# A change to a kernel

A Trainium2 kernel in raw Bass. Each change is traced through the code before it is run; then its result is given, and at the end why.

## The inputs

From the reference program:

~~~python
kernel_name = 'mk_conv_preact_d2_conv_nchw128_r4_5c31e9'
~~~

The reference program's inputs, by name, type and shape:

~~~text
x: float32 [4, 32, 64, 64]
L0_conv_conv_a_w: float32 [16, 32, 3, 3]
L0_conv_conv_a_b: float32 [16]
L0_conv_conv_b_w: float32 [16, 32, 3, 3]
L0_conv_conv_b_b: float32 [16]
L0_conv_bn_a_gamma: float32 [16]
L0_conv_bn_a_beta: float32 [16]
L0_conv_bn_a_mean: float32 [16]
L0_conv_bn_a_var: float32 [16]
L0_conv_bn_b_gamma: float32 [16]
L0_conv_bn_b_beta: float32 [16]
L0_conv_bn_b_mean: float32 [16]
L0_conv_bn_b_var: float32 [16]
L0_conv_att_a_w: float32 [1, 18, 1, 1]
L0_conv_att_a_b: float32 [1]
L0_conv_att_b_w: float32 [1, 18, 1, 1]
L0_conv_att_b_b: float32 [1]
L0_conv_att_bn_a_gamma: float32 [1]
L0_conv_att_bn_a_beta: float32 [1]
L0_conv_att_bn_a_mean: float32 [1]
L0_conv_att_bn_a_var: float32 [1]
L0_conv_att_bn_b_gamma: float32 [1]
L0_conv_att_bn_b_beta: float32 [1]
L0_conv_att_bn_b_mean: float32 [1]
L0_conv_att_bn_b_var: float32 [1]
L0_conv_attn_a_w: float32 [1, 4, 3, 3]
L0_conv_attn_b_w: float32 [1, 4, 3, 3]
L0_conv_scale1: float32 []
L0_conv_scale2: float32 []
L1_conv_offset_w: float32 [18, 32, 3, 3]
L1_conv_offset_b: float32 [18]
L1_conv_mod_w: float32 [9, 32, 3, 3]
L1_conv_mod_b: float32 [9]
L1_conv_weight: float32 [32, 32, 3, 3]
L1_conv_bias: float32 [32]
L1_conv_gamma: float32 [32]
L1_conv_beta: float32 [32]
~~~

## The kernel

This version passes the check below. Parts that the changes do not touch are left out, as marked.

~~~python
import concourse.bass as bass
from concourse import mybir
from contextlib import ExitStack
import itertools
import numpy as np
B, C, H, W = 4, 32, 64, 64
NPIX = H * W
KK = 9
BR = C // 2
P128 = B * C
PAD_T = 2
XR, XC = H + 6, W + 2
AR = H + 2
CH_ROWS = 8
NCH = H // CH_ROWS
HH = H // 2
NQ = HH // CH_ROWS
NT = B * HH
NOFF = 27
NCOL = B * NOFF
ATT_ROWS = KK * B * 2
POS_ROWS = KK * 4
MAP_ROWS = ATT_ROWS + POS_ROWS
IMLEN = H * AR
NATT = B * 2
NPOS = 4
GRP_ROWS = 3 * C
NPART = 3
NXP = NPART * B
SELK = NXP * 2 + 2
KW = KK * C
G3 = 3 * C
GW = KK * G3
ZPIECE = 10
ZLEAD = 6
ZSLOTS = HH + ZLEAD
KEPT = 14
X_ENDS = (0, 2, 4, 6, 7, 8)
BR_EPS, ATT_EPS, GN_EPS, BN_EPS = 1e-3, 1e-5, 1e-5, 1e-5
BANK = 512
CREDIT = 4
V_CB, V_GAMMA, V_BETA, V_MEAN, V_VAR, V_ATTW, V_SCALE, V_DBIAS, V_DGAMMA, V_DBETA = range(10)
A_WGH, A_WGW, A_B, A_GAMMA, A_BETA, A_MEAN, A_VAR = range(7)
def conv_deform_kernel(nc, d, scratch, out):
    f32 = mybir.dt.float32
    bf16 = mybir.dt.bfloat16
    ALU = mybir.AluOpType
    ACT = mybir.ActivationFunctionType
    AX = mybir.AxisListType
    ds = bass.ds
    ctx = ExitStack()
    with ctx:
        def sb(name, shape, dt=f32):
            return ctx.enter_context(nc.sbuf_tensor(name, shape, dt))
        def sem(name):
            return ctx.enter_context(nc.semaphore(name))
        x_sb = sb("x_sb", [P128, NPIX])
        xpad = sb("xpad", [P128, XR, XC])
        vec = sb("vec", [P128, 10])
# ... lines 60 to 75 left out
        hy = sb("hy", [P128, HH * B * KK, 3])
        wzp = sb("wzp", [P128, 2, KW], bf16)
        hx = sb("hx", [P128, 4, KK, W])
        dist = hx[:, :, :, :].rearrange("p a k x -> p a (k x)")
# ... lines 80 to 89 left out
        far_s = sb("far_s", [P128, C])
        zreg = sb("zreg", [P128, ZSLOTS, KW])
        preg = sb("preg", [P128, KK * HH * W], bf16)
        areg = sb("areg", [P128, 2 * B * CH_ROWS * XC])
        wreg = sb("wreg", [P128, NPIX // 2])
        sreg = sb("sreg", [P128, ZSLOTS * P128 // 2])
        w0 = wreg[0:3 * C, 0:3 * C].rearrange("p (x o) -> p x o", x=3)
        def xrep_of(flat):
            return flat[0:3 * C, :].rearrange("p (b n) -> p b n", b=B)
        REP = B * CH_ROWS * XC
        free_p = preg[:, 2 * NPIX:2 * NPIX + 4 * REP].bitcast(f32)
        xrep_homes = (hx[:, :, :, :].rearrange("p a k x -> p (a k x)")[:, 0:REP],
                      zreg[:, :, :].rearrange("p a n -> p (a n)")[:, 0:REP], areg[:, 0:REP])
        xrep = [xrep_of(v) for v in (
            hx[:, :, :, :].rearrange("p a k x -> p (a k x)")[:, 0:REP],
            prod[:, :, :].rearrange("p a n -> p (a n)")[:, 0:REP],
            offs[:, :, :].rearrange("p y n -> p (y n)")[:, 0:REP],
            hy[:, :, :].rearrange("p n r -> p (n r)")[:, 0:REP],
            areg[:, 0:REP], areg[:, REP:2 * REP],
            free_p[:, 0:REP], free_p[:, REP:2 * REP])]
        xrep2 = [xrep_of(v) for v in (xrep_homes[i] for i in (0, 1, 2, 0, 1, 2, 1, 2))]
        REUSES = (None, None, None, 0, 1, 2, 4, 5)
        blkm = wreg[0:GRP_ROWS, KK * P128:(KK + 2) * P128].rearrange("p (s m) -> p s m", s=2)
        mapw = wreg[0:GRP_ROWS, (KK + 2) * P128:(KK + 5) * P128].rearrange("p (x m) -> p x m", x=3)
        tpart = wreg[:, :].bitcast(bf16)
        far_x = wreg[:, 0:6 * P128].rearrange("p (i k m) -> p i k m", i=2, k=3)
        far_z = wreg[:, 6 * P128:6 * P128 + 2 * KW].rearrange("p (i k o) -> p k i o", i=2, k=KK)
        far_p = wreg[:, 6 * P128 + 2 * KW:6 * P128 + 4 * KW].rearrange("p (k i o) -> p k i o", k=KK, i=2)
        offc = sreg[:, 0:2 * BANK].rearrange("p (u n) -> p u n", u=2)
        woff = sreg[0:GRP_ROWS, 2 * BANK:2 * BANK + 3 * C].rearrange("p (x o) -> p x o", x=3)
        xs_sb = sreg[:, 0:ZSLOTS * P128 // 2].bitcast(bf16)
        z_sb = zreg
        zflat = zreg[:, :, :].rearrange("p a n -> p (a n)")
        attrep = zflat[0:GRP_ROWS, 0:AR * AR].rearrange("p (r x) -> p r x", x=AR)
        wz_rep = zflat[:, 2 * AR * AR:2 * AR * AR + KW]
        wz_rest = zflat[:, 2 * AR * AR + KW:2 * AR * AR + 2 * KW]
        wz_parts = zflat[:, 2 * AR * AR + 2 * KW:2 * AR * AR + 3 * KW + KW // 2].bitcast(bf16)\
            .rearrange("p (q n) -> p q n", q=3)
        xparts = zflat[:, ZSLOTS * KW - NPART * ZSLOTS * W:ZSLOTS * KW].bitcast(bf16)\
            .rearrange("p (q n) -> p q n", q=NPART)
        xrest = prod[:, :, :].rearrange("p a n -> p (a n)")[:, HH * B * KK:HH * B * KK + ZPIECE * P128]
        far_tab = zflat[:, NPIX:NPIX + B * KW + 2 * B * P128]
        wz_far = far_tab[:, 0:B * KW].rearrange("p (b n) -> p b n", b=B)
        sel_far = far_tab[0:SELK, B * KW:].bitcast(bf16).rearrange("p (e n) -> p e n", n=P128)
        out_t = zflat[:, 0:NPIX]
        f_sb = preg[:, 0:2 * NPIX].bitcast(f32)
        px = preg[0:SELK, :].rearrange("p (k n) -> p k n", k=KK)
        acc = areg[:, 0:NPIX].rearrange("p (y b o) -> p y b o", y=HH, b=B)
        parts = areg[:, REP:REP + HH * NPART * B * KK // 2].bitcast(bf16)\
            .rearrange("p (y k q b) -> p y k q b", y=HH, k=KK, q=NPART)
        sig = dist[:, 0:2, 0:BANK]
        bstats = dist[:, 0, 0:NCH * 6].rearrange("p (c s) -> p c s", s=6)
        hyt = prod[:, :, :].rearrange("p a n -> p (a n)")[:, 0:HH * B * KK]
        ps = ctx.enter_context(nc.psum_tensor("ps", [P128, 8 * BANK], f32))
        x_loaded = [sem(f"x_loaded{i}") for i in range(len(X_ENDS) - 1)]
        xrep_ready = [sem(f"xrep_ready{c}") for c in range(NCH)]
        xrep_last = [sem(f"xrep_last{c}") for c in range(NCH)]
        zeroed = sem("zeroed")
        w0_loaded = sem("w0_loaded")
        params_loaded = sem("params_loaded")
        map_loaded = sem("map_loaded")
        late_loaded = sem("late_loaded")
        vchain = sem("vchain")
        st_ready = sem("st_ready")
        pool_turns = sem("pool_turns")
        load_turns = sem("load_turns")
        pe_turns = sem("pe_turns")
        warmed = sem("warmed")
        warm_in = sem("warm_in")
        root_in = sem("root_in")
        root_done = sem("root_done")
        x1_ready = sem("x1_ready")
# ... lines 162 to 179 left out
        hx_ready = sem("hx_ready")
        rep2_ready = [sem(f"rep2_ready{c}") for c in range(NCH)]
        rep2_last = [sem(f"rep2_last{c}") for c in range(NCH)]
        cv_ready = sem("cv_ready")
        cv_saved = sem("cv_saved")
        split_low = sem("split_low")
        xparts_low = sem("xparts_low")
        folded = sem("folded")
        far_zeroed = sem("far_zeroed")
        far_loaded = sem("far_loaded")
        off_ready = sem("off_ready")
        off_saved = sem("off_saved")
        parts_ready = sem("parts_ready")
        tp_ready = sem("tp_ready")
        tp_saved = sem("tp_saved")
        px_ready = sem("px_ready")
        mod_ready = sem("mod_ready")
        hya_ready = sem("hya_ready")
        hy_ready = sem("hy_ready")
        quarter_link = sem("quarter_link")
        split = sem("split")
        wz_loaded = sem("wz_loaded")
        wzp_ready = sem("wzp_ready")
        xparts_ready = sem("xparts_ready")
        xparts_stored = sem("xparts_stored")
        xs_loaded = sem("xs_loaded")
        zrow_made = sem("zrow_made")
        zrow_saved = sem("zrow_saved")
        lead_made = sem("lead_made")
        lead_saved = sem("lead_saved")
        dist_made = sem("dist_made")
        dist_ready = sem("dist_ready")
        g_ready = sem("g_ready")
        g_used = sem("g_used")
        acc_ready = sem("acc_ready")
        acc_final = sem("acc_final")
        outt_made = sem("outt_made")
        outt_saved = sem("outt_saved")
        bst_ready = sem("bst_ready")
        bmean_ready = sem("bmean_ready")
        bvar_in = sem("bvar_in")
        bvar_ready = sem("bvar_ready")
        bnc_ready = sem("bnc_ready")
        relu_ready = sem("relu_ready")
        res_ready = sem("res_ready")
        stored = sem("stored")
        reach_in = sem("reach_in")
        reach_t = sem("reach_t")
        reach_col = sem("reach_col")
        reach_row = sem("reach_row")
        reach_read = sem("reach_read")
        reach_ready = sem("reach_ready")
        far_staged = sem("far_staged")
        far_zmade = sem("far_zmade")
        far_zsaved = sem("far_zsaved")
        far_made = sem("far_made")
        far_used = sem("far_used")
        far_turns = sem("far_turns")
        offv = offs[:, :, :].rearrange("p y (b j k) -> p y b j k", b=B, j=3)
        oy_v, ox_v, mod_v = (offv[:, :, :, j, :] for j in range(3))
        def per_tile(ap):
            return ap.rearrange("p (y b k) -> p y b k", y=HH, b=B)
        HALF = W // 2
        ZH = KW // 2
        def dist_ps(bank):
            return ps[:, bank * BANK:(bank + 2) * BANK].rearrange("p (h n) -> p h n", h=2)[:, :, 0:KK * HALF]
        def zt_ps(bank):
            return ps[:, bank * BANK:(bank + 2) * BANK].rearrange("p (h n) -> p h n", h=2)\
                [:, :, KK * HALF:KK * HALF + ZH]
        PAIR_BANKS = (0, 2)
        TAPS = (range(0, BANK // G3), range(BANK // G3, KK))
        def g_ps(u, h):
            at = (4 + 2 * u + h) * BANK
            return ps[:, at:at + len(TAPS[h]) * G3].rearrange("p (k r o) -> p k r o", r=3, o=C)
        tp_ps = ps[0:NPART * B * KK, 4 * BANK:5 * BANK].bitcast(bf16)
        far_ps = [ps[:, (2 + h) * BANK:(2 + h) * BANK + len(TAPS[h]) * 2 * C]
                  .rearrange("p (k i o) -> p k i o", i=2, o=C) for h in range(2)]
        def z_ps(u, bank=6):
            return ps[:, (bank + u) * BANK:(bank + u) * BANK + KW]
        LEAD_BANKS = (0, 0, 2, 2, 0, 0)
        def pair(row):
            return xpad[:, ds(row, 2, step=HH), :]
        def col(i, n=P128):
            return small[0:n, i:i + 1]
        MV, RSTD, BS, BB, MV2, RSTD2, MVB, SQ, MEANB, DB, SC, SH, T0, T1 = \
            0, 2, 3, 4, 5, 7, 8, 10, 11, 12, 14, 15, 16, 17
        ROOT_IN, ROOT_OUT, ROOT_TMP = 40, 44, 48
        PX_DMAS = KK
        NLATE = 3 + B + 4
        NREP = C * 3
        REPLEN = CH_ROWS * XC
        LOADS = [(q * CH_ROWS + (ZLEAD if q else 0), (q + 1) * CH_ROWS + ZLEAD) for q in range(NQ)]
        PIECES = [(q * ZPIECE, min((q + 1) * ZPIECE, ZSLOTS)) for q in range(NQ)]
        NORM1 = NCH // 2 + 1
        block = ctx.enter_context(nc.Block())
        SYNC_ROWS, ACT_ROWS, POOL_ROWS = range(0, 4), range(4, 8), range(8, 12)
        SYNC_ROWS2, ACT_ROWS2, POOL_ROWS2 = range(0, 5), range(5, 7), range(7, 12)
        def replicate(eng, c, rows, homes, done):
            for n in rows:
                b, dy = n // 3, n % 3
                r = c * CH_ROWS + PAD_T - 1 + dy
                eng.dma_start(homes[c][dy * C:(dy + 1) * C, b, :],
                              xpad[b * C:(b + 1) * C, r:r + CH_ROWS, :].rearrange("c r x -> c (r x)"))\
                    .then_inc(done[c], 16)
        def replicate2(eng, c, rows, done=rep2_ready):
            eng.wait_ge(norm2, c + 1)
            if REUSES[c] is not None:
                eng.wait_ge(cv_ready, REUSES[c] + 1)
            replicate(eng, c, rows, xrep2, done)
        FAR = H + 2
        FAR1 = 128
        def far_rows(eng, tile, turn):
            tiles, turns, code = (eng.alloc_register(n) for n in ("far_tiles", "far_turn", "far_code"))
            eng.reg_mov(tiles, 0)
            eng.reg_mov(turns, 0)
            eng.reg_load(code, next_far[0:1, 0:1])
            with eng.While(lambda: eng.snap(code, min_val=0, max_val=NT * FAR1) < NT * FAR1):
                now = eng.snap(code, min_val=0, max_val=NT * FAR1 - 1)
                t = eng.snap(now // FAR1, min_val=0, max_val=NT - 1)
                reach_t = eng.snap(now % FAR1, min_val=1, max_val=FAR)
                y, b = eng.snap(t // B, min_val=0, max_val=HH - 1), eng.snap(t % B, min_val=0, max_val=B - 1)
                tile(b, y, eng.snap(tiles, min_val=0, max_val=NT))
                eng.reg_add(tiles, tiles, 1)
                with eng.Fori(1, reach_t + 1) as e:
                    turn(b, y, e + 1, eng.snap(turns, min_val=0, max_val=NT * FAR))
                    eng.reg_add(turns, turns, 1)
                eng.reg_load(code, next_far[0:1, ds(t + 1, 1)])
        @block.sync
        def _(sync):
            for i, (c0, c1) in enumerate(zip(X_ENDS[:-1], X_ENDS[1:])):
                sync.dma_start(x_sb[:, c0 * BANK:c1 * BANK], d["x"][:, c0 * BANK:c1 * BANK])\
                    .then_inc(x_loaded[i], 16)
            for dy in range(3):
                sync.dma_start(w0[dy * C:(dy + 1) * C, :, :], d["w0"][:, 3 * dy:3 * dy + 3, :])\
                    .then_inc(w0_loaded, 16)
            for i in range(4):
                sync.dma_start(wz_rep[i * C:(i + 1) * C, :], d["wz"]).then_inc(wz_loaded, 16)
            sync.wait_ge(tables_zeroed, 4)
            for dy in range(3):
                for at, n, t0 in ((0, NATT, 0), (NATT, NPOS, ATT_ROWS)):
                    rows = slice(dy * C + at, dy * C + at + n)
                    sync.dma_start(rowm[rows, :], d["rowm"][t0:t0 + n, :]).then_inc(map_loaded, 16)
# ... lines 322 to 338 left out
            def store_parts(q):
                sync.wait_ge(xparts_ready, q + 1)
                sync.wait_ge(xparts_low, q + 1)
                for b in range(B):
                    sync.dma_start(scratch.rearrange("(b q c) f -> b c q f", b=B, q=NPART)
                                   [b, :, :, PIECES[q][0] * P128:PIECES[q][1] * P128],
                                   xparts[b * C:(b + 1) * C, :, PIECES[q][0] * P128:PIECES[q][1] * P128])\
                        .then_inc(xparts_stored, 16)
            def load_piece(b, q):
                f0, f1 = LOADS[q][0] * P128, LOADS[q][1] * P128
                rows = scratch.rearrange("(b r) f -> b r f", b=B)[ds(b, 1), :, f0:f1]\
                    .rearrange("b r f -> (b r) f")
                sync.dma_start(xs_sb[0:NPART * C, f0:f1], rows).then_inc(xs_loaded, 16)
                sync.dma_start(xs_sb[NPART * C:P128, f0:f1], rows[0:C, :]).then_inc(xs_loaded, 16)
            def regroup_offsets(q0, q1, counted, taps=range(KK)):
                n = 2 * CH_ROWS * W
                g, at = q0 // 2, q0 % 2 * n
                sync.wait_ge(px_ready, 16 * (1 + counted))
                sync.wait_ge(tp_saved, q1 + CREDIT)
                for k in taps:
                    sync.dma_start(px[g * NXP:(g + 1) * NXP, k, at:at + (q1 - q0) * n],
                                   tpart[k * NXP:(k + 1) * NXP, q0 * n:q1 * n]).then_inc(px_ready, 16)
            def rows_for(*chunks):
                for c in chunks:
                    replicate2(sync, c, SYNC_ROWS2)
            rows_for(0, 1, 2, 3)
            store_parts(0)
            rows_for(4, 5)
            store_parts(1)
            rows_for(6, 7)
            regroup_offsets(0, 2, 0)
            store_parts(2)
            sync.wait_ge(off_ready, NCH)
            sync.wait_ge(xparts_stored, 16 * B * (NQ - 1))
            load_piece(0, 0)
            regroup_offsets(2, 3, PX_DMAS)
            store_parts(NQ - 1)
            regroup_offsets(3, 4, 2 * PX_DMAS)
            for q in range(1, NQ):
                sync.wait_ge(xs_loaded, 32 * q)
                if q == NQ - 1:
                    sync.wait_ge(xparts_stored, 16 * B * NQ)
                load_piece(0, q)
            with sync.Fori(1, B) as b:
                for q in range(NQ):
                    sync.wait_ge(zrow_made, b * HH + ((q + 1) * CH_ROWS - HH + 2))
                    sync.sem_inc(load_turns, 1)
                    sync.wait_ge(xs_loaded, b * (32 * NQ) + 32 * q)
                    sync.sem_inc(load_turns, 1)
                    load_piece(b, q)
            sync.wait_ge(far_zeroed, 2)
            for b in range(B):
                sync.dma_start(wz_far[b * C:(b + 1) * C, b, :], d["wz"]).then_inc(far_loaded, 16)
            for h in range(2):
                sync.dma_start(sel_far.rearrange("p (e h) n -> p e h n", h=2)[:, :, h, h * W:(h + 1) * W],
                               d["sel"].bitcast(bf16)[:, 0:B, :].rearrange("p b (g x) -> p (b g) x", g=2))\
                    .then_inc(far_loaded, 16)
            for c in range(NCH):
                sync.wait_ge(res_ready, c + 1)
                sync.dma_start(out[:, c * BANK:(c + 1) * BANK], x_sb[:, c * BANK:(c + 1) * BANK])\
                    .then_inc(stored, 16)
            sync.wait_ge(stored, 16 * NCH)
        @block.gpsimd
        def _(pool):
            pool.memset(xpad[:, :, :], 0.0).then_inc(xpad_zeroed, 1)
            pool.memset(attrep, 0.0).then_inc(attpad_zeroed, 1)
            pool.memset(woff[:, :, :], 0.0).then_inc(zeroed, 1)
            pool.memset(offbc[:, :], 0.0).then_inc(zeroed, 1)
            pool.wait_ge(attpad_zeroed, 1)
            for dy in range(3):
                at = dy * C + NATT
                pool.dma_start(attrep[at:at + NPOS, 1:1 + H, :].rearrange("p r x -> p (r x)"),
                               d["pos"][3 * dy * NPOS:(3 * dy + 1) * NPOS, :]).then_inc(pos_loaded, 16)
            for c in range(NCH):
                pool.wait_ge(norm1, (c + 1) // 2 + 1)
                replicate(pool, c, POOL_ROWS, xrep, xrep_last)
            def split_low_rows(q):
                n = PIECES[q][1] - PIECES[q][0]
                at = PIECES[q][0]
                src = xpad[:, at + HH:at + HH + n, 1:1 + W]
                rest = xrest[:, 0:n * P128].rearrange("p (n g x) -> p g n x", g=2, x=W)[:, 1]
# ... lines 420 to 435 left out
            replicate2(pool, 4, POOL_ROWS2, rep2_last)
            split_low_rows(1)
            replicate2(pool, 5, POOL_ROWS2, rep2_last)
            replicate2(pool, 6, POOL_ROWS2, rep2_last)
            split_low_rows(2)
            replicate2(pool, 7, POOL_ROWS2, rep2_last)
            split_low_rows(3)
            far_row = pool.alloc_register("far_row")
            def far_stage(b, y, row, n):
                pool.wait_ge(far_zmade, n + CREDIT)
                pool.sem_inc(pool_turns, 1)
                for i in range(2):
                    for ky in range(3):
                        for g in range(2):
                            at = y * 2 + (g + ky - 1 + PAD_T) + (row * -1 if i else row)
                            pool.reg_alu(far_row, at + FAR, FAR + PAD_T - 1, ALU.max)
                            pool.reg_alu(far_row, far_row, FAR + PAD_T + H, ALU.min)
                            pool.reg_alu(far_row, far_row, FAR, ALU.subtract)
                            r = pool.snap(far_row, min_val=PAD_T - 1, max_val=PAD_T + H)
                            copy = pool.tensor_copy(far_x[:, i, ky, g * W:(g + 1) * W],
                                                    xpad[:, ds(r, 1), 1:1 + W]
                                                    .rearrange("p a x -> p (a x)"))
                copy.then_inc(far_staged, 1)
            for i in range(NT // 2):
                pool.wait_ge(g_used, 2 * i + 2 + CREDIT)
                for g in range(2):
                    slots = prod[:, i % 2 * 2 + g, :].rearrange("p (a n) -> p a n", a=C // 2)
                    moved = 3 * KK - KEPT
                    pool.tensor_tensor(slots[:, :, 0:2 * moved], slots[:, :, 0:2 * moved], slots[:, :, 2 * KEPT:6 * KK],
                                       ALU.add).then_inc(folded, 1)
            pool.wait_ge(acc_ready, NT)
            pool.memset(far_tab[:, 0:B * KW], 0.0).then_inc(far_zeroed, 1)
            pool.memset(far_tab[:, B * KW:], 0.0).then_inc(far_zeroed, 1)
            pool.wait_ge(reach_ready, 2)
            pool.wait_ge(px_ready, 16 * (1 + 3 * PX_DMAS))
            far_rows(pool, lambda b, y, n: None, far_stage)
        @block.tensor
        def _(pe):
            pe.wait_ge(w0_loaded, 16 * 3)
            def conv_chunk(c, u):
                pe.wait_ge(xrep_ready[c], 16 * (len(SYNC_ROWS) + len(ACT_ROWS)))
                pe.wait_ge(xrep_last[c], 16 * len(POOL_ROWS))
                rows = xrep[c].rearrange("p b (r x) -> p b r x", x=XC)
                for dx in range(3):
                    for b in range(B):
                        mm = pe.matmul(ps[b * C:(b + 1) * C, u * BANK:(u + 1) * BANK], w0[:, dx, :],
                                       rows[:, b, :, dx:dx + W], start=dx == 0, stop=dx == 2,
                                       tile_position=(0, b * C))
                mm.then_inc(conv_ready, 1)
            def att_chunk(c, u):
                pe.wait_ge(f_ready, c + (1 + CREDIT))
                pe.wait_ge(att_saved, 2 * c + (CREDIT - 2))
                if c >= 2:
                    pe.wait_ge(att_shifted, c - 1)
                pe.matmul(ps[0:GRP_ROWS, (2 + u) * BANK:(3 + u) * BANK], attw[:, :],
                          f_sb[:, ds(c * BANK, BANK)], start=True, stop=True).then_inc(att_ready, 1)
            def map_chunk(c, u):
                last = min(c + 2, NCH)
                pe.wait_ge(att_saved, 2 * last + CREDIT)
                pe.wait_ge(att_shifted, last)
                pe.wait_ge(sig_ready, c + (CREDIT - 1))
                for dx in range(3):
                    mm = pe.matmul(ps[:, (4 + u) * BANK:(5 + u) * BANK], mapw[:, dx, :],
                                   attrep[:, c * CH_ROWS + 1:(c + 1) * CH_ROWS + 1, dx:dx + W],
                                   start=dx == 0, stop=dx == 2)
                mm.then_inc(map_ready, 1)
# ... lines 502 to 515 left out
            def keep_clock(n):
                for _ in range(n):
                    pe.matmul(ps[:, 7 * BANK:8 * BANK], mapw[:, 0, :],
                              wreg[0:GRP_ROWS, KK * P128:KK * P128 + BANK], start=True, stop=True)
            pe.wait_ge(late_loaded, 16 * NLATE)
            def distance(b, y, bank=0):
                w = sel[:, ds(b, 1), :].rearrange("p a n -> p (a n)")
                for h in range(2):
                    mm = pe.matmul(dist_ps(bank)[:, h, :], w, px[:, :, ds(y * W + h * HALF, HALF)],
                                   start=True, stop=True)
                mm.then_inc(dist_made, 1)
            def conv2_chunk(c):
                pe.wait_ge(rep2_ready[c], 16 * (len(SYNC_ROWS2) + len(ACT_ROWS2)))
                pe.wait_ge(rep2_last[c], 16 * len(POOL_ROWS2))
                if c >= 2:
                    pe.wait_ge(cv_saved, c - 1)
                rows = xrep2[c].rearrange("p b (r x) -> p b r x", x=XC)
                for dx in range(3):
                    for b in range(B):
                        mm = pe.matmul(ps[b * C:(b + 1) * C, c % 2 * BANK:(c % 2 + 1) * BANK], woff[:, dx, :],
                                       rows[:, b, :, dx:dx + W], start=dx == 0, stop=dx == 2,
                                       tile_position=(0, b * C))
                mm.then_inc(cv_ready, 1)
            def turn_chunk(c):
                pe.wait_ge(cv_saved, c + 1)
                if c >= 2:
                    pe.wait_ge(off_saved, c - 1)
                for i in range(4):
                    mm = pe.transpose(ps[:, (2 + c % 2) * BANK + i * P128:(2 + c % 2) * BANK + (i + 1) * P128],
                                      offc[:, c % 2, i * P128:(i + 1) * P128], identf[:, :])
                mm.then_inc(off_ready, 1)
            def parts_quarter(q):
                pe.wait_ge(parts_ready, q + 1)
                pe.wait_ge(tp_saved, q + CREDIT)
                for i in range(CH_ROWS):
                    mm = pe.transpose(tp_ps[:, i * P128:(i + 1) * P128],
                                      parts[:, ds(q * CH_ROWS + i, 1), :, :, :]
                                      .rearrange("p y k q b -> p (y k q b)"), identh[:, :])
                mm.then_inc(tp_ready, 1)
# ... lines 555 to 563 left out
            turn_chunk(NCH - 1)
            parts_quarter(NQ - 2)
            def keep_clock_short(n):
                for _ in range(n):
                    pe.matmul(ps[:, 5 * BANK:6 * BANK], identh[0:SELK, :], tpart[0:SELK, 0:BANK],
                              start=True, stop=True)
            keep_clock_short(2)
            pe.wait_ge(reach_in, NQ)
            pe.transpose(ps[:, 6 * BANK:6 * BANK + P128], reach[:, :], identf[:, :]).then_inc(reach_t, 1)
            keep_clock_short(5)
            parts_quarter(NQ - 1)
            pe.wait_ge(reach_col, 1)
            pe.matmul(ps[0:1, 7 * BANK:7 * BANK + P128], reach_c[:, 1:2], identf[:, :],
# ... lines 577 to 579 left out
            distance(0, 0, PAIR_BANKS[0])
            pe.wait_ge(reach_read, 1)
            distance(0, 1, PAIR_BANKS[1])
            def z_row(n, u, bank=6):
                for i in range(2):
                    mm = pe.matmul(z_ps(u, bank), xs_sb[:, ds(n * P128, P128)], wzp[:, i, :],
                                   start=i == 0, stop=i == 1)
                return mm
            pe.wait_ge(wzp_ready, 4)
            keep_clock_short(3)
            def sample(out, w, z):
                def tap(g, k):
                    s = slice(g * W, (g + 1) * W)
                    return pe.matmul(out(k)[s], w[s, k, :], z(k)[s], start=True, stop=True,
                                     tile_position=(g * W, g * W))
                low, high = TAPS
                for a, b in zip(low, high):
                    tap(0, a)
                    tap(1, b)
                tap(0, low[-1])
                for a, b in zip(high, low):
                    tap(0, a)
                    tap(1, b)
                return tap(1, low[-1])
            for b in range(B):
                pe.wait_ge(xs_loaded, b * (32 * NQ) + 32)
                pe.wait_ge(zrow_saved, b * HH + CREDIT)
                pe.wait_ge(dist_ready, b * HH + 3)
                for j in range(ZLEAD):
                    if j >= 4:
                        pe.wait_ge(lead_saved, b * ZLEAD + (j - 3))
                    z_row(j, j % 2, LEAD_BANKS[j]).then_inc(lead_made, 1)
                for y in range(0, HH, 2):
                    t = b * HH + y
                    if y % CH_ROWS == 0:
                        q = y // CH_ROWS
                        pe.wait_ge(xs_loaded, (b * NQ + q + 1) * 32)
                        if t == CH_ROWS:
                            pe.wait_ge(px_ready, 16 * (1 + 3 * PX_DMAS))
                    pe.wait_ge(dist_ready, t + 3)
                    pe.wait_ge(zrow_saved, t + CREDIT)
                    if y == 0:
                        pe.wait_ge(lead_saved, (b + 1) * ZLEAD)
                    for u in range(2):
                        distance((t + 2 + u) // HH, (t + 2 + u) % HH, PAIR_BANKS[u])
                    for u in range(2):
                        for h in range(2):
                            for i in range(2):
                                mm = pe.matmul(zt_ps(PAIR_BANKS[u])[:, h, :],
                                               xs_sb[:, (y + u + ZLEAD) * P128:(y + u + ZLEAD + 1) * P128],
                                               wzp[:, i, h * ZH:(h + 1) * ZH], start=i == 0, stop=i == 1)
                        mm.then_inc(zrow_made, 1)
                    pe.wait_ge(hx_ready, t + 3)
                    def tap(u, g, k):
                        s, h = slice(g * W, (g + 1) * W), k // len(TAPS[0])
                        return pe.matmul(g_ps(g, h)[u * W:(u + 1) * W, k - TAPS[h][0], :, :], hx[s, (t + u) % 4, k, :],
                                         z_sb[s, y + u + k // 3:y + u + k // 3 + 3, k * C:(k + 1) * C],
                                         start=True, stop=True, tile_position=(g * W, u * W))
                    for turn in range(2):
                        pe.wait_ge(g_used, t + turn + 3)
                        high, low = TAPS[1 - turn], TAPS[turn]
                        for a, c in itertools.zip_longest(low, high):
                            if a is not None:
                                tap(0, 0, a)
                            if c is not None:
                                tap(1, 1, c)
                            if a is not None:
                                mm = tap(1, 0, a)
                            if c is not None:
                                mm = tap(0, 1, c)
                        mm.then_inc(g_ready, 1)
            def far_tile(b, y, n):
                pe.wait_ge(dist_ready, n + (NT + 3))
                pe.wait_ge(far_loaded, 16 * (B + 2))
                half = pe.snap(y // (HH // 2), min_val=0, max_val=1)
                first = pe.snap((y % (HH // 2)) * 2, min_val=0, max_val=HH - 2)
                for i in range(2):
                    for h in range(2):
                        w = sel_far[:, ds(b * 4 + half * 2 + h, 1), :].rearrange("p a n -> p (a n)")
                        mm = pe.matmul(dist_ps(0)[:, i, :], w, px[:, :, ds(first * W + (h * W + i * HALF), HALF)],
                                       start=h == 0, stop=h == 1)
                mm.then_inc(dist_made, 1)
            def far_turn(b, y, row, n):
                pe.wait_ge(far_staged, n + 1)
                for i in range(2):
                    for ky in range(3):
                        s = slice(ky * 3 * C, (ky + 1) * 3 * C)
                        mm = pe.matmul(z_ps(i)[:, s], far_x[:, i, ky, :],
                                       wz_far[:, ds(b, 1), s], start=True, stop=True)
                mm.then_inc(far_zmade, 1)
# ... lines 670 to 672 left out
                def out(k):
                    h = k // len(TAPS[0])
                    return far_ps[h][:, k - TAPS[h][0], :, :]
                sample(out, hx[:, 0], lambda k: far_z[:, k, :, :]).then_inc(far_made, 1)
            pe.wait_ge(acc_ready, NT)
            pe.wait_ge(zrow_saved, NT + CREDIT)
            pe.wait_ge(px_ready, 16 * (1 + 3 * PX_DMAS))
# ... lines 680 to 696 left out
        def _(act):
# ... lines 698 to 711 left out
            def root(i, n=P128, w=1):
                act.wait_ge(root_in, i + 1)
                act.activation(small[0:n, ROOT_OUT:ROOT_OUT + w], small[0:n, ROOT_IN:ROOT_IN + w],
                               ACT.Sqrt).then_inc(root_done, 1)
# ... lines 716 to 723 left out
            def save_branches(c, u):
                act.wait_ge(conv_ready, c + 1)
                act.activation(f_sb[:, ds(c * BANK, BANK)], ps[:, u * BANK:(u + 1) * BANK],
                               ACT.Identity, bias=col(BB), scale=col(BS)).then_inc(f_ready, 1)
            def sigmoid_map(c, u):
                act.wait_ge(map_ready, c + 1)
                act.wait_ge(sig_used, c + (CREDIT - 1))
                act.activation(sig[:, u, :], ps[:, (4 + u) * BANK:(5 + u) * BANK], ACT.Sigmoid)\
                    .then_inc(sig_ready, 1)
            def shift_att(c, u):
                act.wait_ge(att_ready, c + 1)
                act.activation(attrep[2 * C:2 * C + NATT, c * CH_ROWS:(c + 1) * CH_ROWS, 1:1 + W],
                               ps[2 * C:2 * C + NATT, (2 + u) * BANK:(3 + u) * BANK]
                               .rearrange("p (r x) -> p r x", x=W), ACT.Copy).then_inc(att_shifted, 1)
# ... lines 738 to 754 left out
            def distance(t, bank=0):
                act.activation(hx[:, t % 4, :, :].rearrange("p k (h x) -> p h k x", h=2),
                               dist_ps(bank).rearrange("p h (k x) -> p h k x", k=KK), ACT.Abs)\
                    .then_inc(dist_ready, 1)
            def weights(t):
                act.activation(dist[:, t % 4, :], dist[:, t % 4, :],
                               ACT.Relu, bias=rbias[:, 0:1], scale=-1.0).then_inc(hx_ready, 1)
            def offsets(q):
                rows = ds(q * CH_ROWS, CH_ROWS)
                act.wait_ge(off_saved, 2 * q + 2)
                act.activation(mod_v[:, rows], mod_v[:, rows], ACT.Sigmoid).then_inc(mod_ready, 1)
                for r in range(3):
                    act.activation(per_tile(hy[:, :, r])[:, rows], oy_v[:, rows], ACT.Abs,
                                   bias=rbias[:, r:r + 1]).then_inc(hya_ready, 1)
            def save_parts(q):
                rows = ds(q * CH_ROWS, CH_ROWS)
                act.wait_ge(tp_ready, q + 1)
                act.activation(tpart[0:NPART * B * KK, q * CH_ROWS * P128:(q + 1) * CH_ROWS * P128], tp_ps,
                               ACT.Copy).then_inc(tp_saved, 1)
            def save_conv2(c):
                act.wait_ge(cv_ready, c + 1)
                if c >= 2:
                    act.wait_ge(off_ready, c - 1)
                act.activation(offc[:, c % 2, :], ps[:, c % 2 * BANK:(c % 2 + 1) * BANK],
                               ACT.Identity, bias=offbc[:, :]).then_inc(cv_saved, 1)
            def save_offsets(c):
                act.wait_ge(off_ready, c + 1)
                act.activation(offs[:, 4 * c:4 * c + 4, :].rearrange("p t (b n) -> p t b n", b=B),
                               ps[:, (2 + c % 2) * BANK:(3 + c % 2) * BANK]
                               .rearrange("p (t b r) -> p t b r", t=4, b=B)[:, :, :, 0:NOFF],
                               ACT.Copy).then_inc(off_saved, 1)
            for c in range(3):
                replicate2(act, c, ACT_ROWS2)
            act.wait_ge(late_loaded, 16 * NLATE)
            for c in range(NCH):
                if 3 <= c + 2 < NCH:
                    replicate2(act, c + 2, ACT_ROWS2)
                save_conv2(c)
                if c >= 1:
                    save_offsets(c - 1)
                if c >= 2 and c % 2 == 0:
                    offsets(c // 2 - 1)
                if c in (5, 7):
                    save_parts((c - 5) // 2)
            save_offsets(NCH - 1)
            offsets(NQ - 1)
            save_parts(NQ - 2)
            save_parts(NQ - 1)
            for u in range(2):
                act.wait_ge(dist_made, u + 1)
                distance(u, PAIR_BANKS[u])
            for u in range(2):
                act.wait_ge(dist_ready, u + 2)
                weights(u)
            for b in range(B):
                act.wait_ge(xparts_stored, 16 * B * (NQ - 1))
                for j in range(ZLEAD):
                    act.wait_ge(lead_made, b * ZLEAD + (j + 1))
                    act.activation(z_sb[:, j, :], z_ps(j % 2, LEAD_BANKS[j]), ACT.Copy).then_inc(lead_saved, 1)
                for y in range(0, HH, 2):
                    t = b * HH + y
                    if t == CH_ROWS:
                        act.wait_ge(xparts_stored, 16 * B * NQ)
                    both = ps[:, :].rearrange("p (a h n) -> p a h n", h=2, n=BANK)[:, 0:2, :, :]
                    slot = (t + 2) % 4
                    if t >= 2:
                        act.wait_ge(g_ready, t + 3)
                    act.wait_ge(dist_made, t + 4)
                    act.wait_ge(zrow_made, t + 4)
                    for u in range(2):
                        distance(t + u + 2, PAIR_BANKS[u])
                    act.activation(z_sb[:, y + ZLEAD:y + ZLEAD + 2, :].rearrange("p u (h n) -> p u h n", h=2),
                                   both[:, :, :, KK * HALF:KK * HALF + ZH], ACT.Copy).then_inc(zrow_saved, 2)
                    act.wait_ge(dist_ready, t + 5)
                    act.activation(dist[:, slot:slot + 2, :], dist[:, slot:slot + 2, :],
                                   ACT.Relu, bias=rbias[:, 0:1], scale=-1.0).then_inc(hx_ready, 2)
            def far_tile(b, y, n):
                act.wait_ge(dist_made, n + (NT + 3))
                act.wait_ge(hx_ready, n + (NT + 3))
                distance(0)
                act.wait_ge(dist_ready, n + (NT + 4))
                weights(0)
            def far_turn(b, y, row, n):
                act.wait_ge(far_zmade, n + (1 + CREDIT))
                for i in range(2):
                    save = act.activation(far_z[:, :, i, :],
                                          z_ps(i).rearrange("p (k o) -> p k o", k=KK), ACT.Copy)
                save.then_inc(far_zsaved, 1)
            act.wait_ge(reach_ready, 2)
            far_rows(act, far_tile, far_turn)
            act.activation(warm[:, 5:6], warm[:, 0:1], ACT.Sqrt).then_inc(warmed, 1)
            for c in range(NCH):
                act.wait_ge(outt_made, c + 1)
                act.activation(out_t[:, c * BANK:(c + 1) * BANK], ps[:, (c % 4) * BANK:(c % 4 + 1) * BANK],
                               ACT.Identity, bias=vec[:, V_DBIAS:V_DBIAS + 1]).then_inc(outt_saved, 1)
            root(4)
            act.wait_ge(bnc_ready, 1)
            for c in range(NCH):
                act.activation(out_t[:, c * BANK:(c + 1) * BANK], out_t[:, c * BANK:(c + 1) * BANK],
                               ACT.Relu, bias=col(SH), scale=col(SC)).then_inc(relu_ready, 1)
        @block.vector
        def _(vector):
            links = 0
            roots = 0
            def chain(ins):
                nonlocal links
                links += 1
                ins.then_inc(vchain, 1)
                vector.wait_ge(vchain, links)
            def rstd(dst, var, eps):
                nonlocal roots
                n, w = dst.shape
                v, r, t = (small[0:n, i:i + w] for i in (ROOT_IN, ROOT_OUT, ROOT_TMP))
                vector.tensor_scalar(v, var, eps, None, ALU.add).then_inc(root_in, 1)
                roots += 1
                vector.wait_ge(root_done, roots)
                chain(vector.reciprocal(dst, r))
                chain(vector.tensor_tensor(t, dst, dst, ALU.mult))
                chain(vector.scalar_tensor_tensor(t, t, -0.5, v, ALU.mult, ALU.mult))
                chain(vector.scalar_tensor_tensor(dst, t, 1.5, dst, ALU.add, ALU.mult))
            vector.memset(rowm[:, :], 0.0).then_inc(tables_zeroed, 1)
            vector.memset(attt[:, :, :, :], 0.0).then_inc(tables_zeroed, 1)
            vector.memset(attm[:, :], 0.0).then_inc(tables_zeroed, 1)
            vector.memset(blkm[:, :, :], 0.0).then_inc(tables_zeroed, 1)
# ... lines 879 to 910 left out
            R = GRP_ROWS
# ... lines 912 to 914 left out
            M_ATT, M_GH, M_GW, M_PR, M_ONE = (rowm[:, i:i + 1] for i in range(5))
# ... lines 916 to 948 left out
            def save_att(c, u):
                vector.wait_ge(att_ready, c + 1)
                for dy in range(2):
                    r = c * CH_ROWS + 2 - dy
                    vector.tensor_copy(attrep[dy * C:dy * C + NATT, r:r + CH_ROWS, 1:1 + W],
                                       ps[dy * C:dy * C + NATT, (2 + u) * BANK:(3 + u) * BANK]
                                       .rearrange("p (r x) -> p r x", x=W)).then_inc(att_saved, 1)
# ... lines 956 to 967 left out
            def statistics(c):
                vector.wait_ge(x1_ready, c + 1)
                vector.bn_stats(stats[:, c, :], x_sb[:, c * BANK:(c + 1) * BANK]).then_inc(st_ready, 1)
# ... lines 971 to 986 left out
            def link(ins, q, n):
                ins.then_inc(quarter_link, 1)
                vector.wait_ge(quarter_link, q * links_q + (n + 1))
# ... lines 990 to 1020 left out
            def vertical_weights(q):
                rows = ds(q * CH_ROWS, CH_ROWS)
                vector.wait_ge(mod_ready, q + 1)
                for r in range(3):
                    hyr = per_tile(hy[:, :, r])[:, rows]
                    vector.wait_ge(hya_ready, q * 3 + (r + 1))
                    link(vector.tensor_scalar(hyr, hyr, -1.0, 0.0, ALU.add, ALU.min), q, 3 + r)
                    vector.scalar_tensor_tensor(hyr, hyr, -2.0, mod_v[:, rows], ALU.mult, ALU.mult)\
                        .then_inc(hy_ready, 1)
            vector.wait_ge(norm2, NCH)
            with vector.Fori(0, NQ - 1) as q:
                offsets(q)
                vertical_weights(q)
            offsets(NQ - 1)
            vector.wait_ge(reach_t, 1)
            chain(vector.tensor_reduce(reach_c[:, 0:1], ps[:, 6 * BANK:6 * BANK + P128], AX.X, ALU.max))
# ... lines 1037 to 1040 left out
            vector.tensor_copy(reach_i[:, :], ps[0:1, 7 * BANK:7 * BANK + P128]).then_inc(reach_read, 1)
            vertical_weights(NQ - 1)
            vector.wait_ge(reach_read, 1)
            chain(vector.tensor_copy(far_code[:, 1, 0:NT], reach_i[:, :]))
# ... lines 1045 to 1049 left out
                                       None, ALU.add))
            chain(vector.memset(far_code[:, 1, NT:2 * NT], float(FAR1 * NT)))
            for i in range(7):
                a_, b_ = far_code[:, i % 2, :], far_code[:, 1 - i % 2, :]
                chain(vector.tensor_tensor(b_[:, 0:NT], a_[:, 0:NT], a_[:, 1 << i:NT + (1 << i)], ALU.min))
            vector.tensor_copy(next_far[:, :], far_code[:, 1, 0:NT + 1]).then_inc(reach_ready, 2)
            vector.wait_ge(hy_ready, NQ * 3)
            vector.wait_ge(xparts_low, NQ)
            def weigh(i, turn):
                b, y = i // (HH // 2), i % (HH // 2)
                vector.wait_ge(g_ready, 2 * i + turn + 1 + 3)
                for g in range(2):
                    if turn == 0 and i >= 2:
                        vector.wait_ge(acc_ready, 2 * (i - 2) + g + 1)
                    h = g ^ turn
                    at = ((y + g * (HH // 2)) * B + b) * KK
                    wv = hy[:, at:at + KK, :].rearrange("p k r -> p (k r)").unsqueeze(2).unsqueeze(3)\
                        .to_broadcast([P128, 3 * KK, C // 2, 2])
                    pv = prod[:, i % 2 * 2 + g, :].rearrange("p (a n e) -> p n a e", a=C // 2, e=2)
                    n0, n1 = 3 * TAPS[h][0], 3 * (TAPS[h][-1] + 1)
                    gv = g_ps(g, h).rearrange("p k r (a e) -> p (k r) a e", e=2)
                    mul = vector.tensor_tensor(pv[:, n0:n1], gv, wv[:, n0:n1], ALU.mult)
                mul.then_inc(g_used, 1)
            def add_up(i, g):
                b, y = i // (HH // 2), i % (HH // 2)
                vector.wait_ge(folded, 2 * i + g + 1)
                here = acc[:, y + g * (HH // 2), b, :].rearrange("p (a e) -> p a e", e=2)
                vector.tensor_reduce(here, prod[:, i % 2 * 2 + g, :]
                                     .rearrange("p (a n e) -> p a e n", a=C // 2, e=2)[:, :, :, 0:KEPT],
                                     AX.X, ALU.add).then_inc(acc_ready, 1)
            for i in range(NT // 2):
                weigh(i, 0)
                weigh(i, 1)
                if i > 0:
                    add_up(i - 1, 0)
                    add_up(i - 1, 1)
            for g in range(2):
                add_up(NT // 2 - 1, g)
            def far_tile(b, y, n):
                vector.memset(far_r[:, :], 1.0).then_inc(far_turns, 1)
            def far_turn(b, y, row, n):
                oy = offs[:, ds(y, 1), ds(b * NOFF, KK)].rearrange("p a k -> p (a k)")
                mod = offs[:, ds(y, 1), ds(b * NOFF + 2 * KK, KK)].rearrange("p a k -> p (a k)")
                vector.drain()
                vector.tensor_scalar(far_r[:, :], far_r[:, :], 1.0, None, ALU.add)
                vector.drain()
                for i in range(2):
                    vector.tensor_scalar(far_w[:, :, i], oy, far_r[:, :], 2.0,
                                         ALU.add if i else ALU.subtract, ALU.mult)
                vector.drain()
                vector.tensor_scalar(far_u[:, :, :], far_w[:, :, :], -1.0, -2.0, ALU.mult, ALU.add)
                vector.drain()
                vector.scalar_tensor_tensor(far_w[:, :, :], far_w[:, :, :], -2.0, far_u[:, :, :],
                                            ALU.add, ALU.max)
                vector.drain()
                vector.scalar_tensor_tensor(far_w[:, :, :], far_w[:, :, :], 0.0,
                                            mod.unsqueeze(2).to_broadcast([P128, KK, 2]),
                                            ALU.min, ALU.mult)
                vector.drain()
                vector.wait_ge(far_made, n + 1)
                for h in range(2):
                    k0, k1 = TAPS[h][0], TAPS[h][-1] + 1
                    mul = vector.tensor_tensor(far_p[:, k0:k1], far_ps[h],
                                               far_w[:, k0:k1, :].unsqueeze(3)
# ... lines 1114 to 1122 left out
            vector.wait_ge(reach_ready, 2)
            vector.wait_ge(acc_ready, NT)
            far_rows(vector, far_tile, far_turn)
            vector.drain().then_inc(acc_final, 1)
# ... lines 1127 to 1147 left out
def _lay_out(i):
# ... lines 1149 to 1152 left out
    def bf(v):
        return (np.ascontiguousarray(v, f).view(np.uint32) >> 16).astype(np.uint16)
    d = {"x": a["x"].reshape(P128, NPIX)}
    taps = lambda w: np.ascontiguousarray(w.reshape(w.shape[0], w.shape[1], KK))
    both = lambda n: np.concatenate([L0(n.replace("?", "a")), L0(n.replace("?", "b"))])
# ... lines 1158 to 1163 left out
    d["vec"] = np.tile(np.stack(cols, 1), (B, 1))
    ow, ob = L1("offset_w"), L1("offset_b")
    d["woff"] = taps(np.concatenate([ow[0::2], ow[1::2], L1("mod_w")])).transpose(1, 2, 0)
    d["offb"] = np.tile(np.concatenate([ob[0::2], ob[1::2], L1("mod_b")]), (P128, B))
    d["wz"] = taps(L1("weight")).transpose(1, 2, 0).reshape(C, KW)
    per = [[L0(f"att_{s}_w")[0, BR, 0, 0], L0(f"att_{s}_w")[0, BR + 1, 0, 0], L0(f"att_{s}_b")[0],
            L0(f"att_bn_{s}_gamma")[0], L0(f"att_bn_{s}_beta")[0], L0(f"att_bn_{s}_mean")[0],
            L0(f"att_bn_{s}_var")[0]] for s in "ab"]
    d["attp"] = np.tile(np.array(per, f).T[None], (MAP_ROWS, 1, 1))
    tap = np.concatenate([np.repeat(np.arange(KK), B * 2), np.repeat(np.arange(KK), 4)])
    chan = np.concatenate([np.zeros(ATT_ROWS, int), np.tile([1, 2, 3, 0], KK)])
    attn = np.stack([taps(L0("attn_a_w"))[0], taps(L0("attn_b_w"))[0]])
    d["attt"] = np.stack([attn[:, 0, tap], attn[:, chan, tap]]).transpose(2, 0, 1)
    kind = np.concatenate([np.zeros(ATT_ROWS, int), np.tile([1, 2, 3, 4], KK)])
# ... lines 1178 to 1180 left out
    rb = np.concatenate([np.tile(np.repeat(np.arange(B), 2), KK), np.full(POS_ROWS, -1)])
    rbr = np.concatenate([np.tile([0, 1], KK * B), np.full(POS_ROWS, -1)])
# ... lines 1183 to 1214 left out
def kernel(**inputs):
# ... lines 1216 to 1220 left out
    for name, v in data.items():
        arrays[f"in_{name}"] = v
        aps[name] = nc.dram_tensor(f"in_{name}", v.shape, mybir.dt.from_np(v.dtype),
                                   kind="ExternalInput").ap()
    out = nc.dram_tensor("out", (P128, NPIX), mybir.dt.float32, kind="ExternalOutput").ap()
    scratch = nc.dram_tensor("scratch", (B * NPART * C, ZSLOTS * P128), mybir.dt.bfloat16).ap()
# ... lines 1227 to 1230 left out
~~~

## The check

Each version is built for the chip and then run in the instruction-level simulator with its race detector on. The run must end, and the outputs must be finite and agree with the reference within bounds. A version can fail by a data race, a semaphore race, a deadlock, NaN or inf, wrong values, a read of memory that it has not written, or a refusal by the build. The simulator fills memory that was never written with NaN and refuses most reads of bytes that still belong to an earlier tile.

## Change 1, to the kernel above

~~~diff
--- before.py
+++ after.py
@@ -128,7 +128,7 @@
         xparts = zflat[:, ZSLOTS * KW - NPART * ZSLOTS * W:ZSLOTS * KW].bitcast(bf16)\
             .rearrange("p (q n) -> p q n", q=NPART)
         xrest = prod[:, :, :].rearrange("p a n -> p (a n)")[:, HH * B * KK:HH * B * KK + ZPIECE * P128]
-        far_tab = zflat[:, NPIX:NPIX + B * KW + 2 * B * P128]
+        far_tab = zflat[:, 0:B * KW + 2 * B * P128]
         wz_far = far_tab[:, 0:B * KW].rearrange("p (b n) -> p b n", b=B)
         sel_far = far_tab[0:SELK, B * KW:].bitcast(bf16).rearrange("p (e n) -> p e n", n=P128)
         out_t = zflat[:, 0:NPIX]
@@ -207,6 +207,7 @@
         zrow_saved = sem("zrow_saved")
         lead_made = sem("lead_made")
         lead_saved = sem("lead_saved")
+        lead_low = sem("lead_low")
         dist_made = sem("dist_made")
         dist_ready = sem("dist_ready")
         g_ready = sem("g_ready")
@@ -256,6 +257,7 @@
                   .rearrange("p (k i o) -> p k i o", i=2, o=C) for h in range(2)]
         def z_ps(u, bank=6):
             return ps[:, (bank + u) * BANK:(bank + u) * BANK + KW]
+        DVE_LEADS = 4
         LEAD_BANKS = (0, 0, 2, 2, 0, 0)
         def pair(row):
             return xpad[:, ds(row, 2, step=HH), :]
@@ -288,6 +290,7 @@
             replicate(eng, c, rows, xrep2, done)
         FAR = H + 2
         FAR1 = 128
+        FAR_PIECES = 4
         def far_rows(eng, tile, turn):
             tiles, turns, code = (eng.alloc_register(n) for n in ("far_tiles", "far_turn", "far_code"))
             eng.reg_mov(tiles, 0)
@@ -386,7 +389,7 @@
                     sync.wait_ge(xs_loaded, b * (32 * NQ) + 32 * q)
                     sync.sem_inc(load_turns, 1)
                     load_piece(b, q)
-            sync.wait_ge(far_zeroed, 2)
+            sync.wait_ge(far_zeroed, FAR_PIECES)
             for b in range(B):
                 sync.dma_start(wz_far[b * C:(b + 1) * C, b, :], d["wz"]).then_inc(far_loaded, 16)
             for h in range(2):
@@ -463,9 +466,10 @@
                     moved = 3 * KK - KEPT
                     pool.tensor_tensor(slots[:, :, 0:2 * moved], slots[:, :, 0:2 * moved], slots[:, :, 2 * KEPT:6 * KK],
                                        ALU.add).then_inc(folded, 1)
-            pool.wait_ge(acc_ready, NT)
-            pool.memset(far_tab[:, 0:B * KW], 0.0).then_inc(far_zeroed, 1)
-            pool.memset(far_tab[:, B * KW:], 0.0).then_inc(far_zeroed, 1)
+                piece = i - (NT // 2 - HH // 2 + 6)
+                if 0 <= piece < FAR_PIECES:
+                    n = (B * KW + 2 * B * P128) // FAR_PIECES
+                    pool.memset(far_tab[:, piece * n:(piece + 1) * n], 0.0).then_inc(far_zeroed, 1)
             pool.wait_ge(reach_ready, 2)
             pool.wait_ge(px_ready, 16 * (1 + 3 * PX_DMAS))
             far_rows(pool, lambda b, y, n: None, far_stage)
@@ -607,7 +611,7 @@
                 pe.wait_ge(dist_ready, b * HH + 3)
                 for j in range(ZLEAD):
                     if j >= 4:
-                        pe.wait_ge(lead_saved, b * ZLEAD + (j - 3))
+                        pe.wait_ge(lead_low, b * DVE_LEADS + (j - 3))
                     z_row(j, j % 2, LEAD_BANKS[j]).then_inc(lead_made, 1)
                 for y in range(0, HH, 2):
                     t = b * HH + y
@@ -619,7 +623,8 @@
                     pe.wait_ge(dist_ready, t + 3)
                     pe.wait_ge(zrow_saved, t + CREDIT)
                     if y == 0:
-                        pe.wait_ge(lead_saved, (b + 1) * ZLEAD)
+                        pe.wait_ge(lead_low, (b + 1) * DVE_LEADS)
+                        pe.wait_ge(lead_saved, (b + 1) * (ZLEAD - DVE_LEADS))
                     for u in range(2):
                         distance((t + 2 + u) // HH, (t + 2 + u) % HH, PAIR_BANKS[u])
                     for u in range(2):
@@ -808,7 +813,7 @@
                 weights(u)
             for b in range(B):
                 act.wait_ge(xparts_stored, 16 * B * (NQ - 1))
-                for j in range(ZLEAD):
+                for j in range(DVE_LEADS, ZLEAD):
                     act.wait_ge(lead_made, b * ZLEAD + (j + 1))
                     act.activation(z_sb[:, j, :], z_ps(j % 2, LEAD_BANKS[j]), ACT.Copy).then_inc(lead_saved, 1)
                 for y in range(0, HH, 2):
@@ -845,6 +850,8 @@
             act.activation(warm[:, 5:6], warm[:, 0:1], ACT.Sqrt).then_inc(warmed, 1)
             for c in range(NCH):
                 act.wait_ge(outt_made, c + 1)
+                if c == 0:
+                    act.wait_ge(far_loaded, 16 * (B + 2))
                 act.activation(out_t[:, c * BANK:(c + 1) * BANK], ps[:, (c % 4) * BANK:(c % 4 + 1) * BANK],
                                ACT.Identity, bias=vec[:, V_DBIAS:V_DBIAS + 1]).then_inc(outt_saved, 1)
             root(4)
@@ -1077,9 +1084,16 @@
                 vector.tensor_reduce(here, prod[:, i % 2 * 2 + g, :]
                                      .rearrange("p (a n e) -> p a e n", a=C // 2, e=2)[:, :, :, 0:KEPT],
                                      AX.X, ALU.add).then_inc(acc_ready, 1)
+            def lead_rows(b):
+                for j in range(DVE_LEADS):
+                    vector.wait_ge(lead_made, b * ZLEAD + (j + 1))
+                    vector.tensor_copy(z_sb[:, j, :], z_ps(j % 2, LEAD_BANKS[j])).then_inc(lead_low, 1)
+            lead_rows(0)
             for i in range(NT // 2):
                 weigh(i, 0)
                 weigh(i, 1)
+                if (i + 1) % (HH // 2) == 0 and i + 1 < NT // 2:
+                    lead_rows((i + 1) // (HH // 2))
                 if i > 0:
                     add_up(i - 1, 0)
                     add_up(i - 1, 1)
~~~

### Trace

1. The diff in order.
- `far_tab` moves from `zflat` floats 4096..6271 to 0..2175; `wz_far` and `sel_far` move with it.
- A new semaphore `lead_low`, and constants `DVE_LEADS = 4` and `FAR_PIECES = 4`.
- Sync waits `far_zeroed` for 4 instead of 2.
- Pool drops the wait on `acc_ready` NT and two memsets; four memsets run inside the fold loop.
- PE waits `lead_low` for j >= 4, and both `lead_low` and `lead_saved` at y == 0.
- ScalarE saves only lead rows 4 and 5.
- ScalarE waits `far_loaded` before the first `out_t` write.
- VectorE gets `lead_rows(b)`, copying `z_ps` (banks 0..3) into `z_sb` slots 0..3.

2. Sizes. KW = 288, B*KW = 1152, 2*B*P128 = 1024, so `far_tab` has 2176 floats. n = 2176 // 4 = 544, exact. Pieces cover 0..543, 544..1087, 1088..1631 and 1632..2175, the whole table. In slots of 288 floats these touch 0-1, 1-3, 3-5 and 5-7. No byte stays unzeroed.

3. When do the pieces run? NT = 128 and HH = 32, so the offset is 64 - 16 + 6 = 54; pieces 0..3 fall at i = 54, 55, 56, 57. At i = 54 Pool has passed `pool.wait_ge(g_used, 2 * i + 2 + CREDIT)`, that is 114. PE's `g_used` threshold t + turn + 3 and Pool's threshold both fit a starting credit of 4, leaving 110 increments: both turns of `weigh(54)`.

4. Does a PE tap still read slots 0..7 then? Batch 3 begins at i = 48, so i = 54 is y = 12. Taps read `z_sb[s, y + u + k // 3:y + u + k // 3 + 3, ...]`, from slot y upward. Iterations after i = 54 have y >= 14 and read slot 14 or above. Slot 7 was last read at y = 6 (u = 1). Those taps reach Pool through `g_ready`, the VectorE multiply and `g_used`; the Trainium skill's tensor engine page states that matmuls complete in program order, so the last tap's increment covers the earlier ones.

5. Could a writer still touch slots 0..7 after the memset? ScalarE writes slots y+6 and y+7, with 6 and 7 at y = 0 of batch 3, at t = 96. PE waits for that through `zrow_saved` by t = 98, so it precedes `weigh(54)`. Lead slots 0..5 were written even earlier and awaited by PE at y == 0. There is no batch 4. The regions are finished with.

6. The early DMAs. Sync waits 4 on `far_zeroed`, which four Pool completions supply, then loads `wz_far` (4 DMAs) and `sel_far` (2 DMAs). `far_loaded` totals 16*6 = 96, equal to `16 * (B + 2)`. Sync reaches this after its batch loop, which depends on `zrow_made` and `xs_loaded` only. The targets lie in slots 0..7, unused by then.

7. `out_t = zflat[:, 0:NPIX]` now overlaps `far_tab`. If no far tile exists, nothing on PE waits `far_loaded`, so could a DMA land over the output? The added `if c == 0: act.wait_ge(far_loaded, 16 * (B + 2))` precedes the first `out_t` write, and later chunks follow on the same queue. It covers the Pool memsets transitively. With far tiles, PE's reads of `sel_far` and `wz_far` precede, on PE's queue, the transposes counted by `outt_made`; those PE lines are left out (680 to 696), but the added wait does not rest on them.

8. The removed `pool.wait_ge(acc_ready, NT)`. What did it guard besides the memsets? `far_stage` writes `far_x` in `wreg` 0..767, overlapping `tpart`. The `tpart` DMA reads are covered by `pool.wait_ge(px_ready, 16 * (1 + 3 * PX_DMAS))`. PE's `keep_clock_short` reads come before the sampling loop, and Pool's last fold needs every `g_used`. `add_up` uses `prod` and `acc`, not `wreg`. The first `far_stage` may therefore run beside the last `add_up` harmlessly; PE, ScalarE and VectorE keep their own waits.

9. Lead rows by hand, b = 0. `z_ps(j % 2, LEAD_BANKS[j])` gives banks 0, 1, 2, 3, 0, 1. PE writes j = 0..3 freely after `dist_ready` 3 and `zrow_saved` 4. For j = 4 it waits `lead_low` 1, so VectorE has finished reading bank 0; for j = 5 it waits 2, bank 1. ScalarE takes `lead_made` 5 and 6 for rows 4 and 5, while VectorE may still be in banks 2 and 3. No bank is shared by two engines at once.
 At y == 0 PE waits `lead_low` 4 and `lead_saved` 2 before `distance` rewrites banks 0..3.

10. Last batch, b = 3. j = 4 waits 3*4 + 1 = 13, j = 5 waits 14, y == 0 waits 16 and 8. VectorE has issued 4 per batch, ScalarE 2 per batch. `lead_made` targets are 19..22 for VectorE and 23, 24 for ScalarE. Each counter has one incrementing engine, so no wait is ambiguous.

11. Are banks 0..3 free of the previous batch? PE waits `zrow_saved` b*HH + CREDIT and `dist_ready` b*HH + 3; for b = 1, 35 is a credit of 1 plus 34 distances, including the two prefetched ones. ScalarE has therefore read everything there before the lead matmuls begin.

12. Is the order on VectorE a deadlock? At i = 15 it runs `weigh(15, 0)`, `weigh(15, 1)`, then `lead_rows(1)`, then `add_up(14)`. PE's lead matmuls follow taps of i = 15, whose last `g_used` threshold, 34, needs only `weigh(14, 1)`. `xs_loaded` for batch 1 comes from sync on `zrow_made`. ScalarE at t = 30 needs 30 turns done. Nothing there needs `add_up(14)`. `weigh(15)` itself waits `add_up(13)`, already issued at i = 14. At the start, `lead_rows(0)` replaces a wait on `g_ready` that PE would reach only after the leads. The chain advances.

13. Slots 0..3 as VectorE's destination. Earlier occupants are `attrep` and the second `xrep_homes` entry (floats 0..2111, chunks 1, 4, 6). PE waited for the replication DMAs in `conv2_chunk`, and its reads precede `lead_made`. `xparts` begins at 10944 - 7296 = 3648, beyond 1151, so dropping ScalarE's `xparts_stored` wait for these rows exposes nothing. For b >= 1, taps of the previous batch precede the lead matmuls on PE.

14. Legality. `tensor_copy` from fp32 PSUM, 128 by 288 within one bank, to fp32 SBUF is allowed for VectorE. Pool memsets touch SBUF only. Row values are identical to those of the ScalarE copy.

15. Weighing. The riskiest new access is the overlap of `out_t` with the far tables, closed by `act.wait_ge(far_loaded, 16 * (B + 2))`; next is the in-loop memset, closed by the `g_used` wait. The lead-row counts match on first and last trips. No fault stands, so a pass is forecast, with a small reserve for the unprinted lines.

Verdict before the run: it passes the check (chance of passing: 88 in 100).

### Result

The version passed the check. It also gave the right result on a Trainium2 chip.

## Why change 1 passed

A near version failed with a semaphore race:

~~~text
SemaphoreRace: Activation (I-5287) increments semaphore 197:lead_saved from 4 to 5 and is not ordered after PE (I-1390)'s wait for it >= 2, which can be met by DVE (I-6352) (incremented it to 2) and also by this update: on hardware the wait may pass after either.
~~~

From that version to this one:

~~~diff
--- before.py
+++ after.py
@@ -208,4 +208,5 @@
         lead_made = sem("lead_made")
         lead_saved = sem("lead_saved")
+        lead_low = sem("lead_low")
         dist_made = sem("dist_made")
         dist_ready = sem("dist_ready")
@@ -611,5 +612,5 @@
                 for j in range(ZLEAD):
                     if j >= 4:
-                        pe.wait_ge(lead_saved, b * ZLEAD + (j - 3))
+                        pe.wait_ge(lead_low, b * DVE_LEADS + (j - 3))
                     z_row(j, j % 2, LEAD_BANKS[j]).then_inc(lead_made, 1)
                 for y in range(0, HH, 2):
@@ -623,5 +624,6 @@
                     pe.wait_ge(zrow_saved, t + CREDIT)
                     if y == 0:
-                        pe.wait_ge(lead_saved, (b + 1) * ZLEAD)
+                        pe.wait_ge(lead_low, (b + 1) * DVE_LEADS)
+                        pe.wait_ge(lead_saved, (b + 1) * (ZLEAD - DVE_LEADS))
                     for u in range(2):
                         distance((t + 2 + u) // HH, (t + 2 + u) % HH, PAIR_BANKS[u])
@@ -1084,9 +1086,7 @@
                                      AX.X, ALU.add).then_inc(acc_ready, 1)
             def lead_rows(b):
-                if b == 0:
-                    vector.wait_ge(xparts_stored, 16 * B * NQ)
                 for j in range(DVE_LEADS):
                     vector.wait_ge(lead_made, b * ZLEAD + (j + 1))
-                    vector.tensor_copy(z_sb[:, j, :], z_ps(j % 2, LEAD_BANKS[j])).then_inc(lead_saved, 1)
+                    vector.tensor_copy(z_sb[:, j, :], z_ps(j % 2, LEAD_BANKS[j])).then_inc(lead_low, 1)
             lead_rows(0)
             for i in range(NT // 2):
~~~

The place most easily broken is the reuse of PSUM banks 0 and 1 for lead rows 4 and 5, because two engines now save the lead rows. PE guards it with `pe.wait_ge(lead_low, b * DVE_LEADS + (j - 3))`. Only VectorE increments `lead_low`, by 4 a batch in row order, and only ScalarE increments `lead_saved`, by 2.

The near version counted both engines' saves on `lead_saved`. With b = 0 and j = 5 its wait was for 2, meant as "VectorE has copied rows 0 and 1". ScalarE's save of row 4 waits for `lead_made` 5, which `z_row(4)`, issued ahead of that wait on PE, supplies. So one VectorE copy plus that ScalarE save could also make 2. The message names this pair: "Activation (I-5287)" against the wait met by "DVE (I-6352)". PE would then write bank 1 while VectorE may still read row 1 from it. The skill's PSUM page calls two engines on one bank and quadrant a hardware error; for this kernel on a chip that harm is possible but not run.

The deciding rule is the message's: an increment that can also meet a wait must be ordered after it, or after the increments that the wait counts; ScalarE's save of row 4 is ordered after neither the wait for 2 nor VectorE's copy of row 1. The near version's extra `xparts_stored` wait does not order that pair. Both the check and the chip run accept this version.

The trace in hindsight. Step 10 decided it: one incrementing engine per counter, with totals 16 and 8 after b = 3; step 9 gave the bank reuse those counters protect.

Step 12 is false in "`lead_rows(0)` replaces a wait on `g_ready`". It is added before that wait, which `weigh(0, 0)` still performs for 4. The no-deadlock argument survives.

These numbers recount correctly: four pieces of 544, `weigh(54)` at 110 increments, `xparts` from float 3648, thresholds 34 and 35.

Step 7's clause that PE transposes are counted by `outt_made` rests on left-out lines, though its closing wait is printed. The pass shows no fault from it on the check's inputs, and the chip result shows a right result there.

To carry over. When a change splits saves that one engine did between two engines, check for each consumer wait whether the other engine's increment can reach the same semaphore before all the increments that the wait counts have arrived. Here a separate semaphore per saving engine kept each count unambiguous.
